# A change to a kernel

A Trainium2 kernel in raw Bass. Each change is traced through the code before it is run; then its result is given, and at the end why.

## The inputs

From the reference program:

~~~python
kernel_name = 'mk_prb_d2_jaxref_r4_68b412'
~~~

The reference program's inputs, by name, type and shape:

~~~text
L0_attn_x: float32 [2, 1024, 512]
L0_attn_W_q: float32 [512, 512]
L0_attn_W_k: float32 [512, 128]
L0_attn_W_v: float32 [512, 128]
L0_attn_W_o: float32 [512, 512]
L0_ffn_W1: float32 [2048, 512]
L0_ffn_W2: float32 [512, 2048]
L0_ffn_W3: float32 [2048, 512]
L1_attn_Wq: float32 [512, 2048]
L1_attn_Wk: float32 [512, 512]
L1_attn_Wv: float32 [512, 512]
L1_attn_Wo: float32 [2048, 512]
L1_attn_lam: float32 [16]
L1_ffn_Wr: float32 [512, 32]
L1_ffn_Wg: float32 [32, 512, 352]
L1_ffn_Wu: float32 [32, 512, 352]
L1_ffn_Wd: float32 [32, 352, 512]
L1_ffn_Wsg: float32 [512, 1408]
L1_ffn_Wsu: float32 [512, 1408]
L1_ffn_Wsd: float32 [1408, 512]
L1_ffn_Wse: float32 [512, 1]
~~~

## The kernel

This version passes the check below. Parts that the changes do not touch are left out, as marked.

~~~python
from contextlib import ExitStack
import numpy as np
import concourse.bass as bass
from concourse import mybir
F32 = mybir.dt.float32
F32R = mybir.dt.float32r
U32 = mybir.dt.uint32
ALU = mybir.AluOpType
ACT = mybir.ActivationFunctionType
AX = mybir.AxisListType
P = 128
BATCH, SEQ, D = 2, 1024, 512
T = BATCH * SEQ
NT = T // P
KD = D // P
CH = 512
NC = T // CH
# ... lines 18 to 21 left out
QB = SEQ // P
UN0 = QT0 * HPT
F0 = 2048
H1, KV1, HD1, SUB = 16, 4, 128, 64
WINDOW = 128
NEG = -1e30
E, TOPK, CAP, F1, FS = 32, 4, 64, 352, 1408
SLOTS = E * CAP
FT1 = (F1 + P - 1) // P
F1R = F1 - (FT1 - 1) * P
CREDIT = 64
OOB = 1 << 20
SIGNALS = {
    "p0": "w proj read cos sin rotated hi lo v_rows v_taken",
    "h0": "k_loaded q_loaded0 q_loaded1 const peaks max neg neg_rows shift scored exps weighed rec normed "
          "o_taken y added",
    "f0": "raw hi split up sig gated hidden hid_hi parts y added x_hi x_lo",
    "h1": "w wo kvw proj cos sin roped scores masked negmax exps recip2 coef cleared mixed den recipd qproj relu probs "
          "turned pt pv ot y added vrows vtaken lam qdone",
    "f1": "raw hi split up sig gated hidden hid_hi parts y added x_hi x_lo",
    "e": "wloaded0 wloaded1 wloaded2 wloaded3 xloaded0 xloaded1 xt xt_s up sig gated hidden y y_s stored0 stored1 "
         "zeroed",
}
def ds(start, n):
    return bass.ds(start, n)
def shape_constants():
    pos = np.arange(SEQ, dtype=np.float32)
    half = HD0 // 2
    freq = np.float32(1.0) / np.power(np.float32(10000.0), np.arange(half, dtype=np.float32) / np.float32(half))
    ang = pos[:, None] * freq[None, :].astype(np.float32)
    c, s = np.cos(ang).astype(np.float32), np.sin(ang).astype(np.float32)
    cos0 = np.tile(np.repeat(c.T, 2, axis=0), (HPT, 1))
    sgn = np.tile(np.array([-1.0, 1.0], np.float32), P // 2)[:, None]
    sin0 = np.tile(np.repeat(s.T, 2, axis=0), (HPT, 1)) * sgn
    inv = np.float32(1.0) / np.power(np.float32(10000.0), np.arange(0, HD1, 2, dtype=np.float32) / np.float32(HD1))
    ang1 = pos[:, None] * inv[None, :].astype(np.float32)
    cos1 = np.tile(np.cos(ang1).astype(np.float32).T, (2, 1))
    sin1 = np.tile(np.sin(ang1).astype(np.float32).T, (2, 1))
# ... lines 60 to 63 left out
    band = np.concatenate([np.where(k > q, 0.0, NEG), np.where(k <= q, 0.0, NEG)], axis=1)
    before = (q < k).astype(np.float32)
    misc = np.concatenate([np.eye(P), h, band, before, np.ones((P, P))], axis=1)
    expert = np.tile(np.arange(E, dtype=np.float32), (P, NT, 1)).reshape(P, NT * E)
    f = np.float32
    return {"rope0": np.ascontiguousarray(np.concatenate([cos0, sin0], axis=1), f),
            "rope1": np.ascontiguousarray(np.concatenate([cos1, sin1], axis=1), f),
            "misc": np.ascontiguousarray(misc, f),
            "blocks": np.ascontiguousarray(np.eye(P // 4, CH // P).repeat(P, axis=1), f), "expert": np.ascontiguousarray(expert, f)}
def build(nc, ins, out):
    consts = {k: nc.inline_tensor(v, name="c_" + k) for k, v in shape_constants().items()}
    consts = {k: (v if isinstance(v, bass.AP) else v.ap()) for k, v in consts.items()}
    xe_dram = nc.dram_tensor("xe_dram", [SLOTS, D], F32).ap()
    ye_dram = nc.dram_tensor("ye_dram", [SLOTS, D], F32).ap()
    with ExitStack() as top:
        used = {}
        def sb(ctx, name, shape, dt=F32):
            used[name] = used.get(name, 0) + 1
            return ctx.enter_context(nc.sbuf_tensor(name if used[name] == 1 else f"{name}_{used[name]}", shape, dt))
        def sem(name):
            return top.enter_context(nc.semaphore(name))
        bank = top.enter_context(nc.psum_tensor("bank", [P, 8, 512], F32))
        X = sb(top, "X", [P, NT, D])
        xnT = sb(top, "xnT", [P, KD, T])
        misc = sb(top, "misc", [P, 6 * P])
        ident, had, band = misc[:, 0:P], misc[:, P:2 * P], misc[:, 2 * P:4 * P]
        before, ones = misc[:, 4 * P:5 * P], misc[:, 5 * P:6 * P]
        env = dict(nc=nc, ins=ins, out=out, sb=sb, sem=sem, bank=bank, X=X, xnT=xnT, ident=ident, had=had,
                   band=band, before=before, ones=ones, consts=consts, misc=misc, xe=xe_dram, ye=ye_dram)
        env.update({kind: {n: sem(f"{kind}_{n}") for n in names.split()} for kind, names in SIGNALS.items()})
        layer_norm(env, "0", first=True)
        attention0(env)
        feed_forward0(env)
        with ExitStack() as moe:
            r = dict(slot=sb(moe, "slot", [P, NT, TOPK], U32), wk=sb(moe, "wk", [P, NT, TOPK]),
                     gshared=sb(moe, "gshared", [P, NT]))
            with ExitStack() as rows:
# ... lines 101 to 108 stand in the diff
def layer_norm(env, tag, first=False, rows=None):
    nc, X, xnT, bank, ident = env["nc"], env["X"], env["xnT"], env["bank"], env["ident"]
    sem = env["sem"]
    x_loaded = sem("ln_x" + tag)
    stats_done, aggr_done, var_done, sd_done, rstd_done = (sem(f"ln_{n}{tag}") for n in
                                                           ("stats", "aggr", "var", "sd", "rstd"))
    xn_ready, xt_ready, xt_taken = (sem(f"ln_{n}{tag}") for n in ("xn", "xt", "taken"))
    QL = 4
    with ExitStack() as ctx:
        stats = env["sb"](ctx, "ln_stats" + tag, [P, NT, 6])
        mv = env["sb"](ctx, "ln_mv" + tag, [P, NT, 2])
        sd = env["sb"](ctx, "ln_sd" + tag, [P, 2, NT])
        xn = rows if rows is not None else env["sb"](ctx, "ln_xn" + tag, [P, 2, D])
        slots = NT if rows is not None else 2
        block = ctx.enter_context(nc.Block())
        if first:
            @block.gpsimd
            def _(pool):
                for kind in SIGNALS:
                    for s in env[kind].values():
                        pool.sem_inc(s, CREDIT)
            @block.sync
            def _(sp):
                src = env["ins"]["L0_attn_x"].rearrange("b (n p) d -> p (b n) d", p=P)
                sp.dma_start(env["misc"][:, :], env["consts"]["misc"]).then_inc(x_loaded, 16)
                for c in range(QL):
                    n = NT // QL
                    sp.dma_start(X[:, c * n:(c + 1) * n, :], src[:, c * n:(c + 1) * n, :]).then_inc(x_loaded, 16)
                sp.wait_ge(x_loaded, 16 * (QL + 1))
# ... lines 138 to 157 left out
        def _(pe):
            if first:
                pe.wait_ge(x_loaded, 16 * (QL + 1))
            for n in range(NT):
                pe.wait_ge(xn_ready, n + 1)
                if n >= 4:
                    pe.wait_ge(xt_taken, n - 3)
                for k in range(KD):
                    mm = pe.transpose(bank[:, n % 4, k * P:(k + 1) * P], xn[:, n % slots, k * P:(k + 1) * P], ident)
                mm.then_inc(xt_ready, 1)
        @block.scalar
        def _(act):
            act.wait_ge(var_done, 1)
            act.activation(sd[:, 1, :], sd[:, 0, :], ACT.Sqrt).then_inc(sd_done, 1)
            for n in range(NT):
                act.wait_ge(xt_ready, n + 1)
                act.activation(xnT[:, :, n * P:(n + 1) * P], bank[:, n % 4, :].rearrange("p (k t) -> p k t", k=KD),
                               ACT.Copy).then_inc(xt_taken, 1)
def wait(engine, signal, count):
    engine.wait_ge(signal, count + CREDIT)
def attention0(env):
    nc, sb, ins = (env[k] for k in ("nc", "sb", "ins"))
    NF = QT0 + 2
    with ExitStack() as ctx:
# ... lines 182 to 184 left out
        for b in range(BATCH):
            with ExitStack() as c2:
                w = sb(c2, "wqkv", [P, KD, NF * P])
                rope = sb(c2, "rope0", [P, 2, SEQ])
                project0(env, c2, b, t, w, rope, NF)
            heads0(env, b, t)
def project0(env, ctx, b, t, w, rope, NF):
    nc, xnT, bank, ident, sb, ins, S = (env[k] for k in ("nc", "xnT", "bank", "ident", "sb", "ins", "p0"))
# ... lines 193 to 201 left out
    with nc.Block() as block:
        @block.sync
        def _(sp):
            for c0, c1, name in ((0, D, "W_q"), (D, D + P, "W_k"), (D + P, D + 2 * P, "W_v")):
                sp.dma_start(w[:, :, c0:c1], ins["L0_attn_" + name].rearrange("(k p) n -> p k n", p=P)).then_inc(S["w"], 16)
            sp.dma_start(rope[:, :, :], env["consts"]["rope0"].rearrange("p (a s) -> p a s", a=2)).then_inc(S["w"], 16)
            if b == 0:
                sp.dma_start(t["wo"][:, :, :], ins["L0_attn_W_o"].rearrange("(k p) n -> p k n", p=P)).then_inc(S["w"], 16)
            wait(sp, S["w"], loaded)
        @block.tensor
        def _(pe):
            wait(pe, S["w"], loaded)
            with pe.Fori(0, HALVES) as h:
                for f in range(NF):
                    wait(pe, S["read"], turn(h, NF) + f - (1 if f < NF - 4 else 3))
                    for k in range(KD):
                        mm = pe.matmul(bank[:, f % 4, :], w[:, k, f * P:(f + 1) * P],
                                       xnT[:, k, ds(h * CH + b * SEQ, CH)], start=(k == 0), stop=(k == KD - 1))
                    mm.then_inc(S["proj"], 1)
                wait(pe, S["read"], turn(h, NF) + NF)
                wait(pe, S["v_taken"], turn(h, 1))
                for s in range(CH // P):
                    mm = pe.transpose(bank[:, 6, s * P:(s + 1) * P], vT[:, s * P:(s + 1) * P], ident)
                mm.then_inc(S["v_rows"], 1)
        @block.vector
        def _(dve):
            wait(dve, S["w"], loaded)
            with dve.Fori(0, HALVES) as h:
                for f in range(NF):
                    wait(dve, S["proj"], turn(h, NF) + f + 1)
# ... lines 232 to 237 left out
                    dve.tensor_tensor(direct[:, f % 2, :], bank[:, f % 4, :], rope[:, 0, ds(h * CH, CH)],
                                      ALU.mult).then_inc(S["cos"], 1)
# ... lines 240 to 242 left out
                    dve.tensor_tensor(swapped[:, f % 2, :], swapped[:, f % 2, :], rope[:, 1, ds(h * CH, CH)],
                                      ALU.mult).then_inc(S["sin"], 1)
                    wait(dve, S["sin"], n + 1)
# ... lines 246 to 254 left out
        def _(act):
            with act.Fori(0, HALVES) as h:
                for f in range(NR):
                    wait(act, S["rotated"], turn(h, NR) + f + 1)
                    act.activation(parts(f, h)[0], rot[:, f % 2, :], ACT.Copy).then_inc(S["hi"], 1)
                wait(act, S["v_rows"], turn(h, 1) + 1)
                act.activation(t["v"][:, ds(h * (CH // P), CH // P), :, :],
                               bank[:, 6, :].rearrange("p (s j d) -> p s j d", j=KV0, d=HD0),
                               ACT.Copy).then_inc(S["v_taken"], 1)
        @block.gpsimd
        def _(pool):
            with pool.Fori(0, HALVES) as h:
                for f in range(NR):
                    wait(pool, S["hi"], turn(h, NR) + f + 1)
                    hi, lo = parts(f, h)
                    pool.tensor_tensor(lo, rot[:, f % 2, :], hi.bitcast(F32), ALU.subtract).then_inc(S["lo"], 1)
def heads0(env, b, t):
    nc, X, bank, ident, ones, sb, S = (env[k] for k in ("nc", "X", "bank", "ident", "ones", "sb", "h0"))
    scale = float(HD0) ** -0.5
    CHUNKS, SUBS, STEPS = SEQ // CH, CH // P, QB // 2
# ... lines 275 to 277 left out
    PAIRS = UN0 // 2
    with ExitStack() as ctx:
        qp = sb(ctx, "q_parts", [P, 2 * GROUP, CH], F32R)
        kp = sb(ctx, "k_parts", [P, KV0, SEQ], F32R)
        probs = sb(ctx, "probs", [P, 2, 2, 2, CH])
# ... lines 283 to 286 left out
        oT = sb(ctx, "oT", [P, KD, CH])
# ... lines 288 to 290 left out
        with nc.Block() as block:
            @block.sync
            def _(sp):
                sp.dma_start(blocks[R:, :, :], env["consts"]["blocks"].rearrange("p (s q) -> p s q", s=SUBS)).then_inc(
                    S["k_loaded"], 16)
                for j in range(KV0):
                    for r, part in enumerate(("k_hi", "k_hi", "k_lo")):
                        sp.dma_start(kp[HD0 * r:HD0 * (r + 1), j, :].bitcast(F32),
                                     t[part][HD0 * j:HD0 * (j + 1), :].bitcast(F32)).then_inc(S["k_loaded"], 16)
                with sp.Fori(0, CHUNKS) as c:
                    for g in range(QT0):
                        wait(sp, S["scored"], at(c, UN0 * STEPS) + (g - 1) * GROUP * STEPS)
                        for j in range(GROUP):
                            for r, part in enumerate(("q_hi", "q_lo", "q_hi")):
                                sp.dma_start(qp[HD0 * r:HD0 * (r + 1), g % 2 * GROUP + j, :].bitcast(F32),
                                             t[part][HD0 * j:HD0 * (j + 1), g, ds(c * CH, CH)].bitcast(F32)).then_inc(
                                    S[f"q_loaded{g % 2}"], 16)
            @block.gpsimd
            def _(pool):
                pool.memset(kp[R:, :, :].bitcast(F32), 1.0).then_inc(S["const"], 1)
                wait(pool, S["const"], 2 * b + 1)
                pool.memset(neg[:, :, :], 0.0).then_inc(S["const"], 1)
# ... lines 313 to 448 left out
            def _(act):
                with act.Fori(0, CHUNKS) as c:
# ... lines 451 to 454 left out
                    for w in range(PAIRS):
                        for s in range(STEPS):
                            for x in range(2):
# ... lines 458 to 460 left out
                                act.activation(probs[:, x, s % 2, :, :], bank[:, 2 + 2 * x:4 + 2 * x, :], ACT.Exp,
                                               scale=scale).then_inc(S["exps"], 1)
# ... lines 463 to 465 left out
def swiglu(env, tag, block, ctx, tiles, gate_up, wd, ready, ready_value, scale=None, gate=None):
    nc, sb, X, xnT, bank, S = (env[k] for k in ("nc", "sb", "X", "xnT", "bank", "f" + tag))
    SUBS, G, PER = CH // P, 2, 4
# ... lines 469 to 501 left out
    def _(sp):
        load(sp, 0, G)
        def emit(i, sizes, last):
            for a, size, first, nxt in plan(i, sizes, last):
                if nxt:
                    load(sp, *nxt[1:])
        turns(sp, emit)
# ... lines 509 to 594 left out
    def _(pool):
        low(pool, 0, 0, G)
        def emit(i, sizes, last):
            for a, size, first, nxt in plan(i, sizes, last):
                if nxt:
                    low(pool, nxt[1], nxt[0], nxt[2])
        turns(pool, emit)
# ... lines 602 to 640 left out
def feed_forward0(env):
    nc, bank, had, sem, sb, ins = (env[k] for k in ("nc", "bank", "had", "sem", "sb", "ins"))
    HT = F0 // P
    CW = 128
    with ExitStack() as ctx:
# ... lines 646 to 648 left out
        with ExitStack() as c2:
            ping = sb(c2, "ping", [P, HT, CW])
            pong = sb(c2, "pong", [P, HT, CW])
            with nc.Block() as block:
                @block.sync
                def _(sp):
                    for q in range(4):
                        sp.dma_start(w2[:, 4 * q:4 * q + 4, :], ins["L0_ffn_W2"].rearrange(
                            "(h p) d -> p h d", p=P)[:, 4 * q:4 * q + 4, :]).then_inc(loaded[q], 16)
                @block.tensor
                def _(pe):
                    for c in range(D // CW):
                        if c:
                            pe.wait_ge(flat, 4 * c)
                        for q in range(4):
                            pe.wait_ge(loaded[q], 16)
                            mm = pe.matmul(bank[:, q, :], had, w2[:, 4 * q:4 * q + 4, c * CW:(c + 1) * CW],
                                           start=True, stop=True)
                            mm.then_inc(raw, 1)
                @block.scalar
                def _(act):
                    for c in range(D // CW):
                        if c:
                            act.wait_ge(bf, 8 * c)
                        for q in range(4):
                            act.wait_ge(raw, 4 * c + q + 1)
                            act.activation(ping[:, 4 * q:4 * q + 4, :],
                                           bank[:, q, :].rearrange("p (a n) -> p a n", n=CW),
                                           ACT.Copy).then_inc(flat, 1)
                @block.vector
                def _(dve):
                    for c in range(D // CW):
# ... lines 681 to 683 left out
                        for st in range(4):
                            h = 1 << st
                            src = bufs[st].rearrange("p (g two h) n -> p g two h n", two=2, h=h)
# ... lines 687 to 697 left out
        with nc.Block() as block:
            swiglu(env, "0", block, ctx, HT, (ins["L0_ffn_W1"], ins["L0_ffn_W3"]), w2, bf, 8 * (D // CW),
                   scale=float(F0) ** -0.5)
def route(env, r):
    nc, xnT, bank, ident, sem, sb, ins = (env[k] for k in ("nc", "xnT", "bank", "ident", "sem", "sb", "ins"))
    W = E + 1
    loaded, lgT, lgT_s, lg, lg_s, cnt, chain, ex = (sem("r_" + n) for n in
                                                    ("loaded", "lgT", "lgTs", "lg", "lgs", "cnt", "chain", "exp"))
    with ExitStack() as ctx:
# ... lines 707 to 718 left out
        exps = sb(ctx, "exps", [P, NT, TOPK])
# ... lines 720 to 722 left out
        with nc.Block() as block:
            @block.sync
            def _(sp):
                sp.dma_start(wr[:, :, 0:E], ins["L1_ffn_Wr"].rearrange("(k p) n -> p k n", p=P)).then_inc(loaded, 16)
                sp.dma_start(wr[:, :, E:W], ins["L1_ffn_Wse"].rearrange("(k p) n -> p k n", p=P),
                             allow_slow_non_contiguous=True).then_inc(loaded, 16)
                sp.dma_start(iota[:, :, :], env["consts"]["expert"].rearrange("p (n e) -> p n e", e=E)).then_inc(loaded, 16)
                sp.wait_ge(loaded, 48)
            @block.tensor
            def _(pe):
# ... lines 733 to 746 left out
                pe.matmul(bank[:, 6, :], env["before"], mask[:, :, :], start=True, stop=True).then_inc(lg, 1)
                pe.matmul(bank[:, 7, :], env["ones"], mask[:, :, :], start=True, stop=True).then_inc(lg, 1)
            @block.scalar
            def _(act):
                for c in range(NC):
                    act.wait_ge(lgT, c + 1)
                    act.activation(logT[:, c * CH:(c + 1) * CH], bank[0:W, c, :], ACT.Copy).then_inc(lgT_s, 1)
                for g in range(2):
                    act.wait_ge(lg, 2 * (g + 1))
                    act.activation(log[:, 8 * g:8 * g + 8, :],
                                   bank[:, 4 + g, 0:8 * W].rearrange("p (n e) -> p n e", e=W),
                                   ACT.Copy).then_inc(lg_s, 1)
                act.wait_ge(ex, 1)
                act.activation(exps[:, :, :], slotf[:, :, :], ACT.Exp).then_inc(lg_s, 1)
                act.wait_ge(lg_s, 3)
                act.activation(r["gshared"][:, :], log[:, :, E], ACT.Sigmoid).then_inc(lg_s, 1)
            @block.vector
            def _(dve):
# ... lines 765 to 778 left out
                step(dve.tensor_tensor(slotf[:, :, :], top[:, :, 0:TOPK],
                                       top[:, :, 0:1].to_broadcast([P, NT, TOPK]), ALU.subtract))
                dve.sem_inc(ex, 1)
                for k in range(TOPK):
# ... lines 783 to 788 left out
                dve.wait_ge(lg, NC + 2)
# ... lines 790 to 795 left out
                step(dve.tensor_tensor(tmp[:, :, :], tmp[:, :, :], base[:, :, :], ALU.add))
                step(dve.scalar_tensor_tensor(out=slotv[:, :, :], in0=iota[:, :, :], scalar=float(CAP),
                                              in1=tmp[:, :, :], op0=ALU.mult, op1=ALU.add))
                dve.wait_ge(lg_s, 3)
                for k in range(TOPK):
                    step(dve.tensor_tensor(tmp[:, :, :], hot[:, k], slotv[:, :, :], ALU.mult))
                    step(dve.tensor_reduce(slotf[:, :, k], tmp[:, :, :], AX.X, ALU.add))
                step(dve.tensor_copy(r["slot"][:, :, :], slotf[:, :, :]))
                step(dve.tensor_scalar(ok[:, :, :], slotf[:, :, :], float(SLOTS), None, ALU.is_lt))
                step(dve.tensor_reduce(sums[:, 0, :], exps[:, :, :], AX.X, ALU.add))
                step(dve.reciprocal(sums[:, 1, :], sums[:, 0, :]))
# ... lines 807 to 836 stand in the diff
    scale = float(SUB) ** -0.5
    UN = 2 * NT
    S = env["h1"]
    with ExitStack() as ctx:
        wq = sb(ctx, "wq1", [P, KD, 2 * P])
        wo = sb(ctx, "wo1", [P, 2, D])
        wk = sb(ctx, "wk1", [P, KD, 2 * P])
        q = sb(ctx, "q1", [P, 2, T])
        k_ = sb(ctx, "k1", [P, 2, T])
        v = sb(ctx, "v1", [P, NT, 2 * P])
        rope = sb(ctx, "rope1", [P, 2, SEQ])
        lam = sb(ctx, "lam", [P, H1])
        tr = sb(ctx, "tr", [P, 4, CH])
        ms = sb(ctx, "ms", [P, 4, 2, 2 * P])
        mix = sb(ctx, "mix", [P, 4, 2 * P])
# ... lines 852 to 930 stand in the diff
        x, y, op, o = (first, second, ALU.subtract, out1) if half == 0 else (second, first, ALU.add, out2)
        dve.tensor_tensor(tr[:, 2 * half, :], x, cos, ALU.mult)
        dve.tensor_tensor(tr[:, 2 * half + 1, :], y, sin, ALU.mult).then_inc(S[pa], 1)
        wait(dve, S[pa], at(done + half + 1))
        last = dve.tensor_tensor(o, tr[:, 2 * half, :], tr[:, 2 * half + 1, :], op)
        if half == 1:
            last.then_inc(S[pc], 1)
def attention1_pairs(env, block, S, g, PAIRS, UN, scale, wq, wo, q, k_, v, rope, lam, tr, ms, mix, pt, oT, sm):
    nc, X, xnT, bank, ident, band, sem, ins = (env[k] for k in ("nc", "X", "xnT", "bank", "ident", "band", "sem",
                                                                "ins"))
    def base(i, per):
        return i * per + g * PAIRS * per
    UC = UN // NC
    def pairs(engine, emit):
        with engine.Fori(0, PAIRS - 1) as i:
            emit(i, False)
        emit(PAIRS - 1, True)
# ... lines 948 to 950 left out
    def _(sp):
        wq_v = ins["L1_attn_Wq"].rearrange("(k p) n -> p k n", p=P)
        wo_v = ins["L1_attn_Wo"].rearrange("(h p) n -> p h n", p=P)
        sp.dma_start(wq[:, :, :], wq_v[:, :, g * PAIRS * 2 * P:(g * PAIRS + 1) * 2 * P]).then_inc(S["w"], 16)
        def fill(i, last):
            if not last:
                col = sp.snap(i * 2 * P + (g * PAIRS + 1) * 2 * P)
                wait(sp, S["qproj"], base(i, NC) + NC)
                sp.dma_start(wq[:, :, :], wq_v[:, :, ds(col, 2 * P)]).then_inc(S["w"], 16)
            head = i * 2 + g * PAIRS * 2
            head = head if last else sp.snap(head)
            wait(sp, S["y"], base(i, NT))
            sp.dma_start(wo[:, :, :], wo_v[:, ds(head, 2), :]).then_inc(S["wo"], 16)
        pairs(sp, fill)
    @block.tensor
    def _(pe):
        def queries(c, first_bank, part):
            a = part // 2
            for k in (part % 2 * 2, part % 2 * 2 + 1):
                mm = pe.matmul(bank[:, first_bank + a, :], wq[:, k, a * P:(a + 1) * P],
                               xnT[:, k, c * CH:(c + 1) * CH], start=(k == 0), stop=(k == KD - 1))
            if part == 3:
                mm.then_inc(S["qproj"], 1)
        wait(pe, S["w"], base(0, 16) + 16)
        for c in range(NC):
            if c > 1 or g:
                wait(pe, S["roped"], base(0, NC) + c - 1)
            for part in range(4):
                queries(c, 4 if c % 2 == 0 else 0, part)
        wait(pe, S["roped"], base(0, NC) + NC)
        def fill(i, last):
            def scores(u):
                n, h = u // 2, u % 2
                k0, kn = keys(n)
                rows = slice(SUB * h, SUB * (h + 1))
                if u % 8 == 0:
                    wait(pe, S["roped"], base(i, NC) + n // 4 + 1)
                wait(pe, S["masked"], base(i, UN) + u - 1)
# ... lines 989 to 991 left out
                mm.then_inc(S["scores"], 1)
            def turn(u):
                kn = keys(u // 2)[1]
                wait(pe, S["probs"], base(i, UN) + u + 1)
                wait(pe, S["pt"], base(i, UN) + u - 1)
# ... lines 997 to 999 left out
            def weigh(u):
                n, h = u // 2, u % 2
                k0, kn = keys(n)
                wait(pe, S["pt"], base(i, UN) + u + 1)
                wait(pe, S["ot"], base(i, UN) + u - 1)
# ... lines 1005 to 1008 left out
            def project(n):
                if n == 0:
                    wait(pe, S["wo"], base(i, 16) + 16)
                wait(pe, S["ot"], base(i, UN) + 2 * n + 2)
# ... lines 1013 to 1017 left out
            for s in range(UN + 6):
# ... lines 1019 to 1026 left out
                c, part = s // UC - 1, s % UC
                if not last and c >= 0 and part < 4:
                    if c == 0 and part == 0:
                        wait(pe, S["w"], base(i, 16) + 32)
                    if part == 0:
                        wait(pe, S["roped"], base(i, NC) + NC + c)
# ... lines 1033 to 1035 left out
    def _(dve):
        def turn_queries(i, c, first_bank, halves):
            wait(dve, S["qproj"], base(i, NC) + c + 1)
            wait(dve, S["roped"], base(i, NC) + c)
# ... lines 1040 to 1043 left out
        if g:
            wait(dve, S["scores"], base(0, UN))
        for c in range(NC):
            turn_queries(0, c, 4 if c % 2 == 0 else 0, (0, 1))
        def fill(i, last):
            def mask(u):
                kn = keys(u // 2)[1]
                w = kn * P
                wait(dve, S["mixed"], base(i, UN) + u - 3)
                wait(dve, S["scores"], base(i, UN) + u + 1)
                dve.memset(sm[:, u % 4, 11:12], 0.0).then_inc(S["cleared"], 1)
# ... lines 1055 to 1058 left out
                m.then_inc(S["masked"], 1)
            def combine(u):
# ... lines 1061 to 1063 left out
                wait(dve, S["exps"], base(i, UN) + u + 1)
                dve.reciprocal(b[:, 6:7], b[:, 5:6]).then_inc(S["recip2"], 1)
                wait(dve, S["recip2"], base(i, UN) + u + 1)
                dve.scalar_tensor_tensor(out=b[:, 7:8], in0=b[:, 4:5], scalar=b[:, 6:7],
                                         in1=nlam(i, h), op0=ALU.mult, op1=ALU.mult).then_inc(S["coef"], 1)
                wait(dve, S["coef"], base(i, UN) + u + 1)
                wait(dve, S["turned"], base(i, UN) + u - 3)
                dve.scalar_tensor_tensor(out=mix[:, u % 4, 0:w], in0=ms[:, u % 4, 1, 0:w], scalar=b[:, 7:8],
                                         in1=ms[:, u % 4, 0, 0:w], op0=ALU.mult, op1=ALU.add).then_inc(S["mixed"], 1)
            def normalise(u):
                w = keys(u // 2)[1] * P
                b = sm[:, u % 4, :]
                wait(dve, S["relu"], base(i, UN) + u + 1)
                dve.scalar_tensor_tensor(out=b[:, 9:10], in0=b[:, 4:5], scalar=1e-6, in1=b[:, 8:9],
                                         op0=ALU.mult, op1=ALU.add).then_inc(S["den"], 1)
                wait(dve, S["den"], base(i, UN) + u + 1)
                dve.reciprocal(b[:, 10:11], b[:, 9:10]).then_inc(S["recipd"], 1)
# ... lines 1081 to 1103 left out
    def _(act):
        def fill(i, last):
            for s in range(UN + 5):
                if s < UN:
# ... lines 1108 to 1110 left out
                    for a in range(2):
                        ex = act.activation(ms[:, u % 4, a, 0:w], ms[:, u % 4, a, 0:w], ACT.Exp,
                                            scale=-1.0, bias=sm[:, u % 4, a:a + 1], accum_out=sm[:, u % 4, 4 + a:5 + a])
# ... lines 1114 to 1120 left out
                if 3 <= s < UN + 3:
                    u = s - 3
                    w = keys(u // 2)[1] * P
                    wait(act, S["turned"], base(i, UN) + u + 1)
                    wait(act, S["pv"], base(i, UN) + u - 1)
                    act.activation(pt[:, u % 2, 0:w], bank[:, 2 + u % 2, 0:w], ACT.Copy).then_inc(S["pt"], 1)
                if s >= 5:
                    u = s - 5
                    n, h = u // 2, u % 2
                    wait(act, S["pv"], base(i, UN) + u + 1)
                    wait(act, S["y"], base(i, NT) + n - 1)
                    act.activation(oT[:, n % 2, h, :], bank[:, 2 + u % 2, 2 * P:3 * P], ACT.Copy).then_inc(S["ot"], 1)
        pairs(act, fill)
def feed_forward1(env, r):
    nc, sem, sb, ins = (env[k] for k in ("nc", "sem", "sb", "ins"))
    HT = FS // P
    with ExitStack() as ctx:
        loaded = sem("f1_loaded")
        wd = sb(ctx, "wsd", [P, HT, D])
        with nc.Block() as block:
            @block.gpsimd
            def _(pool):
                pool.dma_start(wd[:, :, :], ins["L1_ffn_Wsd"].rearrange("(h p) d -> p h d", p=P)).then_inc(loaded, 16)
                pool.wait_ge(loaded, 16)
# ... lines 1145 to 1147 left out
def experts(env):
    nc, bank, ident, sb, ins, S = (env[k] for k in ("nc", "bank", "ident", "sb", "ins", "e"))
    FP = FT1 * P
    NB = 4
    FULL = (FT1 - 1) * P
    with ExitStack() as ctx:
# ... lines 1154 to 1161 left out
        with nc.Block() as block:
            @block.gpsimd
            def _(pool):
                pool.memset(wg[:, :, :, F1:], 0.0).then_inc(S["zeroed"], 1)
                pool.memset(wu[:, :, :, F1:], 0.0).then_inc(S["zeroed"], 1)
                wait(pool, S["zeroed"], 2)
                pool.memset(wd[F1R:, :, FT1 - 1, :], 0.0).then_inc(S["zeroed"], 1)
            @block.sync
            def _(sp):
                with sp.Fori(0, E // NB) as i:
                    pair = [sp.snap(i * NB * CAP + p * P) for p in range(NB // 2)]
                    expert = [sp.snap(i * NB + j) for j in range(NB)]
                    for j in range(NB):
                        if j % 2 == 0:
                            wait(sp, S["xt"], i * (NB // 2) + j // 2 - 1)
                            sp.dma_start(xr[:, j // 2, :], env["xe"][ds(pair[j // 2], P), :]).then_inc(
# ... lines 1178 to 1189 left out
            def _(pe):
                wait(pe, S["zeroed"], 3)
# ... lines 1192 to 1227 left out
            def _(act):
                with act.Fori(0, E // NB) as i:
                    rows = [act.snap(i * NB * CAP + j * CAP) for j in range(NB)]
# ... lines 1231 to 1235 left out
                    def store(j):
                        wait(act, S["y"], i * NB + j + 1)
                        wait(act, S[f"stored{j % 2}"], i * (NB // 2) * 16 + (j // 2) * 16)
                        act.activation(ys[:, j % 2, :], bank[0:CAP, 4 + j % 2, :], ACT.Copy).then_inc(S["y_s"], 1)
                        wait(act, S["y_s"], i * NB + j + 1)
                        act.dma_start(env["ye"][ds(rows[j], CAP), :], ys[:, j % 2, :]).then_inc(S[f"stored{j % 2}"], 16)
# ... lines 1242 to 1249 left out
            def _(dve):
                with dve.Fori(0, E // NB) as i:
                    def rows(p):
                        wait(dve, S["xt"], i * (NB // 2) + p + 1)
                        wait(dve, S["up"], i * NB + 2 * p - 2)
                        dve.tensor_copy(xT[:, p], bank[:, p, :].rearrange("p (k c) -> p k c", k=KD)).then_inc(S["xt_s"], 1)
                    rows(0)
                    for j in range(NB):
# ... lines 1258 to 1260 left out
                        u = bank[:, 2 + j % 2, FT1 * CAP:2 * FT1 * CAP].rearrange("p (t c) -> p t c", c=CAP)
                        dve.tensor_tensor(hT[:, j % 2], g, sg[:, j % 2], ALU.mult).then_inc(S["gated"], 1)
                        wait(dve, S["gated"], i * NB + j + 1)
                        dve.tensor_tensor(hT[:, j % 2], u, hT[:, j % 2], ALU.mult).then_inc(S["hidden"], 1)
                        if j == 0:
                            rows(1)
def combine(env, r):
    nc, X, sem, sb = (env[k] for k in ("nc", "X", "sem", "sb"))
    G = 4
    cleared, got, used, stored = sem("c_clear"), [sem(f"c_got{s}") for s in range(G)], sem("c_used"), sem("c_stored")
    out_v = env["out"].rearrange("b (n p) d -> p (b n) d", p=P)
# ... lines 1272 to 1293 stand in the diff
                        if k:
                            dve.wait_ge(used, TOPK * n + k)
                        dve.scalar_tensor_tensor(out=X[:, n, :], in0=y[:, n % G, k, :], scalar=r["wk"][:, n, k:k + 1],
                                                 in1=X[:, n, :], op0=ALU.mult, op1=ALU.add).then_inc(used, 1)
            @block.sync
            def _(sp):
                for n in range(NT):
                    sp.wait_ge(used, TOPK * (n + 1))
                    sp.dma_start(out_v[:, n, :], X[:, n, :]).then_inc(stored, 16)
                sp.wait_ge(stored, 16 * NT)
_INS = ['L0_attn_x', 'L0_attn_W_q', 'L0_attn_W_k', 'L0_attn_W_v', 'L0_attn_W_o', 'L0_ffn_W1', 'L0_ffn_W2',
        'L0_ffn_W3', 'L1_attn_Wq', 'L1_attn_Wk', 'L1_attn_Wv', 'L1_attn_Wo', 'L1_attn_lam', 'L1_ffn_Wr', 'L1_ffn_Wg',
        'L1_ffn_Wu', 'L1_ffn_Wd', 'L1_ffn_Wsg', 'L1_ffn_Wsu', 'L1_ffn_Wsd', 'L1_ffn_Wse']
def _lay_out(name, a):
# ... lines 1308 to 1312 left out
    if name == "L1_attn_Wk":
# ... lines 1314 to 1317 left out
def kernel(**inputs):
# ... lines 1319 to 1324 left out
    for name in _INS:
        a = _lay_out(name, _np.asarray(inputs[name]))
        arrays[f"in_{name}_dram"] = a
        args[name] = nc.dram_tensor(f"in_{name}_dram", a.shape, _mybir.dt.from_np(a.dtype), kind="ExternalInput").ap()
    out = nc.dram_tensor("out_0_dram", (BATCH, SEQ, D), F32, kind="ExternalOutput").ap()
# ... lines 1330 to 1332 left out
~~~

## The check

Each version is built for the chip and then run in the instruction-level simulator with its race detector on. The run must end, and the outputs must be finite and agree with the reference within bounds. A version can fail by a data race, a semaphore race, a deadlock, NaN or inf, wrong values, a read of memory that it has not written, or a refusal by the build. The simulator fills memory that was never written with NaN and refuses most reads of bytes that still belong to an earlier tile.

## Change 1, to the kernel above

~~~diff
--- before.py
+++ after.py
@@ -101,8 +101,7 @@
                 r["xn"] = sb(rows, "xn_rows", [P, NT, D])
                 layer_norm(env, "1", rows=r["xn"])
                 route(env, r)
-                dispatch(env, r)
-            attention1(env)
+                attention1(env, r)
             feed_forward1(env, r)
             experts(env)
             combine(env, r)
@@ -807,30 +806,22 @@
                 step(dve.tensor_tensor(ok[:, :, :], ok[:, :, :], exps[:, :, :], ALU.mult))
                 for k in range(TOPK):
                     step(dve.tensor_tensor(r["wk"][:, :, k], ok[:, :, k], sums[:, 1, :], ALU.mult))
-def dispatch(env, r):
-    nc, sem, sb = (env[k] for k in ("nc", "sem", "sb"))
-    zeroed, sent, z = sem("d_zeroed"), sem("d_sent"), sem("d_z")
-    env["sent"] = sent
-    with ExitStack() as ctx:
-        zero = sb(ctx, "zero", [P, D])
-        with nc.Block() as block:
-            @block.gpsimd
-            def _(pool):
-                pool.memset(zero[:, :], 0.0).then_inc(z, 1)
-                pool.wait_ge(zeroed, 16 * SLOTS // P)
-                for n in range(NT):
-                    for k in range(TOPK):
-                        pool.indirect_dma_start(env["xe"], bass.IndirectOffsetOnAxis(ap=r["slot"][:, n, k:k + 1], axis=0),
-                                                r["xn"][:, n, :], None, bounds_check=SLOTS - 1,
-                                                oob_is_err=False).then_inc(sent, 16)
-                pool.wait_ge(sent, 16 * NT * TOPK)
-            @block.sync
-            def _(sp):
-                sp.wait_ge(z, 1)
-                for m in range(SLOTS // P):
-                    sp.dma_start(env["xe"][m * P:(m + 1) * P, :], zero[:, :]).then_inc(zeroed, 16)
-                sp.wait_ge(zeroed, 16 * SLOTS // P)
-def attention1(env):
+def dispatch(env, r, block, zero):
+    zeroed, sent, z = env["sem"]("d_zeroed"), env["sem"]("d_sent"), env["sem"]("d_z")
+    @block.gpsimd
+    def _(pool):
+        pool.memset(zero[:, :], 0.0).then_inc(z, 1)
+        pool.wait_ge(z, 1)
+        for m in range(SLOTS // P):
+            pool.dma_start(env["xe"][m * P:(m + 1) * P, :], zero[:, :]).then_inc(zeroed, 16)
+        pool.wait_ge(zeroed, 16 * SLOTS // P)
+        for n in range(NT):
+            for k in range(TOPK):
+                pool.indirect_dma_start(env["xe"], bass.IndirectOffsetOnAxis(ap=r["slot"][:, n, k:k + 1], axis=0),
+                                        r["xn"][:, n, :], None, bounds_check=SLOTS - 1,
+                                        oob_is_err=False).then_inc(sent, 16)
+        pool.wait_ge(sent, 16 * NT * TOPK)
+def attention1(env, r):
     nc, X, xnT, bank, ident, band, sem, sb, ins = (env[k] for k in ("nc", "X", "xnT", "bank", "ident", "band", "sem",
                                                                     "sb", "ins"))
     PAIRS = H1 // 4
@@ -852,79 +843,79 @@
         pt = sb(ctx, "pt1", [P, 2, 2 * P])
         oT = sb(ctx, "oT1", [P, 2, 2, P])
         sm = sb(ctx, "sm1", [P, 4, 12])
-        wv = wk
-        with nc.Block() as block:
-            @block.sync
-            def _(sp):
-                sp.dma_start(rope[:, :, :], env["consts"]["rope1"].rearrange("p (a s) -> p a s", a=2)).then_inc(S["lam"], 16)
-                sp.dma_start(lam[:, :], ins["L1_attn_lam"].partition_broadcast(P)).then_inc(S["lam"], 16)
-                wait(sp, S["lam"], 32)
-            @block.vector
-            def _(dve):
+        zero = sb(ctx, "zero", [P, D])
+        wv = wq
+        for g in range(2):
+            with nc.Block() as block:
+                @block.sync
+                def _(sp):
+                    for name, w in (("L1_attn_Wk", wk), ("L1_attn_Wv", wv)):
+                        sp.dma_start(w[:, :, :], ins[name].rearrange("(k p) n -> p k n", p=P)[
+                            :, :, 2 * P * g:2 * P * (g + 1)]).then_inc(S["kvw"], 16)
+                        if g == 0 and w is wk:
+                            sp.dma_start(rope[:, :, :], env["consts"]["rope1"].rearrange(
+                                "p (a s) -> p a s", a=2)).then_inc(S["lam"], 16)
+                            sp.dma_start(lam[:, :], ins["L1_attn_lam"].partition_broadcast(P)).then_inc(S["lam"], 16)
+                project_keys_values(env, block, S, g, wk, wv, k_, v, rope, lam, tr)
+            with nc.Block() as block:
+                if g == 0:
+                    dispatch(env, r, block, zero)
+                attention1_pairs(env, block, S, g, PAIRS, UN, scale, wq, wo, q, k_, v, rope, lam, tr, ms, mix, pt,
+                                 oT, sm)
+def project_keys_values(env, block, S, g, wk, wv, k_, v, rope, lam, tr):
+    nc, xnT, bank, ident = (env[k] for k in ("nc", "xnT", "bank", "ident"))
+    STEPS = [(part, c) for part in range(2) for c in range(NC)]
+    before, rounds = 2 * NC * g, NC * g
+    @block.tensor
+    def _(pe):
+        def rows(c):
+            wait(pe, S["qdone"], before + NC + c + 1)
+            if c or g:
+                wait(pe, S["vtaken"], rounds + c)
+            for s in range(CH // P):
+                for a in range(2):
+                    mm = pe.transpose(bank[:, 4 + s // 2, (s % 2) * 2 * P + a * P:(s % 2) * 2 * P + (a + 1) * P],
+                                      tr[:, 2 * (c % 2) + a, s * P:(s + 1) * P], ident)
+            mm.then_inc(S["vrows"], 1)
+        for n, (part, c) in enumerate(STEPS):
+            if c == 0:
+                wait(pe, S["kvw"], 32 * g + 16 * (part + 1))
+            if n >= 2 or g:
+                wait(pe, S["qdone"], before + n - 1)
+            for a in range(2):
+                for k in range(KD):
+                    mm = pe.matmul(bank[:, 2 * (n % 2) + a, :], (wv if part else wk)[:, k, a * P:(a + 1) * P],
+                                   xnT[:, k, c * CH:(c + 1) * CH], start=(k == 0), stop=(k == KD - 1))
+            mm.then_inc(S["proj"], 1)
+            if part and c:
+                rows(c - 1)
+        rows(NC - 1)
+    @block.vector
+    def _(dve):
+        for n, (part, c) in enumerate(STEPS):
+            if g == 0 and n == 0:
                 wait(dve, S["lam"], 32)
                 dve.tensor_scalar(lam[:, :], lam[:, :], -1.0, None, ALU.mult).then_inc(S["lam"], 1)
-                wait(dve, S["lam"], 33)
-        for g in range(2):
-            for part in range(2):
-                src = ins["L1_attn_Wk" if part == 0 else "L1_attn_Wv"]
-                with nc.Block() as block:
-                    n0 = (2 * g + part)
-                    project_rope(env, block, S, "k" if part == 0 else "v", n0, g,
-                                 src.rearrange("(k p) n -> p k n", p=P)[:, :, 2 * P * g:2 * P * (g + 1)],
-                                 wk, k_, v, rope, tr)
-            with nc.Block() as block:
-                attention1_pairs(env, block, S, g, PAIRS, UN, scale, wq, wo, q, k_, v, rope, lam, tr, ms, mix, pt,
-                                 oT, sm)
-def project_rope(env, block, S, kind, n0, g, src, wk, k_, v, rope, tr):
-    nc, xnT, bank, ident = (env[k] for k in ("nc", "xnT", "bank", "ident"))
-    rounds = NC * g
-    @block.sync
-    def _(sp):
-        sp.dma_start(wk[:, :, :], src).then_inc(S["kvw"], 16)
-        wait(sp, S["kvw"], 16 * (n0 + 1))
-    @block.tensor
-    def _(pe):
-        wait(pe, S["kvw"], 16 * (n0 + 1))
-        for c in range(NC):
-            if c >= 2 or n0:
-                wait(pe, S["qdone"], n0 * NC + c - 1)
-            for a in range(2):
-                for k in range(KD):
-                    mm = pe.matmul(bank[:, 2 * (c % 2) + a, :], wk[:, k, a * P:(a + 1) * P],
-                                   xnT[:, k, c * CH:(c + 1) * CH], start=(k == 0), stop=(k == KD - 1))
-            mm.then_inc(S["proj"], 1)
-            if kind == "v":
-                wait(pe, S["qdone"], n0 * NC + c + 1)
-                if c or g:
-                    wait(pe, S["vtaken"], rounds + c)
-                for s in range(CH // P):
-                    for a in range(2):
-                        mm = pe.transpose(bank[:, 4 + s // 2, (s % 2) * 2 * P + a * P:(s % 2) * 2 * P + (a + 1) * P],
-                                          tr[:, a, s * P:(s + 1) * P], ident)
-                mm.then_inc(S["vrows"], 1)
-    @block.vector
-    def _(dve):
-        for c in range(NC):
-            wait(dve, S["proj"], n0 * NC + c + 1)
-            if c or n0:
-                wait(dve, S["qdone"], n0 * NC + c)
-            if kind == "v":
-                if c or g:
-                    wait(dve, S["vrows"], rounds + c)
-                dve.tensor_copy(tr[:, 0:2, :], bank[:, 2 * (c % 2):2 * (c % 2) + 2, :]).then_inc(S["qdone"], 1)
+            wait(dve, S["proj"], before + n + 1)
+            if n or g:
+                wait(dve, S["qdone"], before + n)
+            if part:
+                if c > 1 or g:
+                    wait(dve, S["vrows"], rounds + c - 1)
+                dve.tensor_copy(tr[:, 2 * (c % 2):2 * (c % 2) + 2, :], bank[:, 2 * (n % 2):2 * (n % 2) + 2, :]).then_inc(
+                    S["qdone"], 1)
             else:
-                rotate(dve, S, bank[:, 2 * (c % 2), :], bank[:, 2 * (c % 2) + 1, :],
+                rotate(dve, S, bank[:, 2 * (n % 2), :], bank[:, 2 * (n % 2) + 1, :],
                        k_[:, 0, c * CH:(c + 1) * CH], k_[:, 1, c * CH:(c + 1) * CH],
                        rope[:, 0, (c % 2) * CH:(c % 2 + 1) * CH], rope[:, 1, (c % 2) * CH:(c % 2 + 1) * CH], tr,
                        (rounds + c) * 2, lambda n: n)
-    if kind == "v":
-        @block.scalar
-        def _(act):
-            for c in range(NC):
-                wait(act, S["vrows"], rounds + c + 1)
-                act.activation(v[:, c * 4:(c + 1) * 4, :],
-                               bank[:, 4:6, :].rearrange("p a (s n) -> p (a s) n", n=2 * P),
-                               ACT.Copy).then_inc(S["vtaken"], 1)
+    @block.scalar
+    def _(act):
+        for c in range(NC):
+            wait(act, S["vrows"], rounds + c + 1)
+            act.activation(v[:, c * 4:(c + 1) * 4, :],
+                           bank[:, 4:6, :].rearrange("p a (s n) -> p (a s) n", n=2 * P),
+                           ACT.Copy).then_inc(S["vtaken"], 1)
 def rotate(dve, S, first, second, out1, out2, cos, sin, tr, done, at, names=("cos", "qdone"), halves=(0, 1)):
     pa, pc = names
     for half in halves:
@@ -1272,22 +1263,21 @@
     with ExitStack() as ctx:
         y = sb(ctx, "cy", [P, G, TOPK, D])
         with nc.Block() as block:
-            @block.scalar
-            def _(act):
-                pass
             @block.gpsimd
             def _(pool):
                 for n in range(NT):
                     if n >= G:
                         pool.wait_ge(used, TOPK * (n - G + 1))
-                    pool.memset(y[:, n % G], 0.0).then_inc(cleared, 1)
-                    pool.wait_ge(cleared, n + 1)
+                    else:
+                        pool.wait_ge(cleared, n + 1)
                     for k in range(TOPK):
                         pool.indirect_dma_start(y[:, n % G, k, :], None, env["ye"],
                                                 bass.IndirectOffsetOnAxis(ap=r["slot"][:, n, k:k + 1], axis=0),
                                                 bounds_check=SLOTS - 1, oob_is_err=False).then_inc(got[n % G], 16)
             @block.vector
             def _(dve):
+                for n in range(G):
+                    dve.memset(y[:, n], 0.0).then_inc(cleared, 1)
                 for n in range(NT):
                     dve.wait_ge(got[n % G], 16 * TOPK * (n // G + 1))
                     for k in range(TOPK):
~~~

### Trace

1. The diff, hunk by hunk.
 - `build`: `dispatch` and `attention1` merge; `attention1(env, r)` now runs while `xn_rows` is still allocated.
 - `dispatch`: its own Block and its sync function go. Pool clears `zero`, DMAs it to `xe`, then scatters. Semaphores `d_z`, `d_zeroed`, `d_sent`; `env["sent"]` goes.
 - `attention1`: adds `zero`, sets `wv = wq`, and uses one Block per g for keys and values. Sync issues Wk, rope, lam and Wv; dispatch shares the g=0 pairs Block.
 - `project_keys_values`: replaces `project_rope`; banks 0-5, `tr` halves, and semaphores kvw, proj, qdone, vrows, vtaken, lam.
 - `combine`: the empty scalar function goes. The clearing of `cy` moves to Vector and happens once per slot, for four slots.

2. Space, per partition. X 32768 + xnT 32768 + misc 3072 = 68608. The moe tiles take 576 and `xn_rows` 32768. Attention1: three 4096 weights (12288), q/k/v 49152, rope 8192, lam 64, tr 8192, ms 8192, mix 4096, pt 2048, oT 2048, sm 192, zero 2048, which is 96512. The total is 198464 bytes against about 212992 usable, so it fits.

3. Dispatch. `pool.memset(zero...)` increments z and `pool.wait_ge(z, 1)` precedes the 16 clearing DMAs (2048/128). `zeroed` must reach 256 before the first scatter, which is the full total. `sent` reaches 16*64 = 1024 and is waited on before the Block ends. Could the pairs code overwrite `xn` or `slot` meanwhile? The printed pairs lines touch wq, wo, q, tr, ms, mix, pt, oT and sm; neither is among them, and `rows` is still open. `slot` was written in route's Block, which has closed. No printed line reads `env["sent"]`.

4. Combine. Vector clears y[0..3], so `cleared` goes 1..4. Pool for n=0 waits 1 and for n=3 waits 4. For n=4 it waits used >= 4*(1), meaning slot 0's four reads are done; n=15 waits 48, covering tile 11. Does an out-of-range slot at n >= 4 now expose stale rows? They would be rows of an earlier tile, or the first zeros, hence finite. `ok` is `slotf < SLOTS`, multiplied into `wk`, so the weight is 0 and the product is 0. `got[n % G]` is waited on at its full 64 per round. That suspicion closes.

5. Reuse of wq as wv. At g=0 wq is loaded with Wv, read by PE in steps n=4..7, then reloaded with Wq in the next Block. At g=1 Wv overwrites wq after the pairs Block. That Block issues 1+3 wq loads and PE's waits reach the fourth (`base(i,16)+32` at i=2 is 64), so no Wq DMA is left in flight. No clash.

6. PSUM and `tr`. Step n writes banks 2*(n%2) and +1 after qdone >= before+n-1: n=2 needs 1, n=7 needs 6, which releases the step two earlier. `rows(c)` waits qdone before+4+c+1: c=0 needs 5, c=3 needs 8. It needs vtaken c before rewriting banks 4-5. Vector's c=2 copy rewrites tr[0:2] after vrows >= 1, from rows(0); c=3 needs 2. Could this lock? PE issues rows(0) after step n=5, which needs only qdone 4, and rows(0) needs qdone 5 from Vector's n=4, which waits proj 5. For n=6 Vector waits vrows 1, already ahead in PE order. For g=1, before=8 and rounds=4: c=0 waits vrows 3 and c=1 waits 4, both met earlier. No lock.

7. lam. Two DMAs raise `lam` by 32, and Vector waits for the full 32 before using lam or rope. The in-place negation is read only in the later pairs Block. The removed `wait(sp, S["lam"], 32)` is replaced by Vector's wait. Ordered.

8. kvw. Sync runs `for name, w in (("L1_attn_Wk", wk), ("L1_attn_Wv", wv))`, each `sp.dma_start(...).then_inc(S["kvw"], 16)`. No wait lies between the two. The old code had one load per Block, with `wait(sp, S["kvw"], 16 * (n0 + 1))`; that wait and the Block boundary went with it. PE at n=0, g=0 does `wait(pe, S["kvw"], 32 * g + 16 * (part + 1))`, that is 16 above the credit, then reads `wk`. Can increments of the Wv load help meet that 16? The Trainium skill's page on DMA says each of the up to 16 engines posts its own +1 as its share lands, and that completion is not FIFO per issuing engine. It also says that two in-flight DMAs sharing a semaphore can satisfy the first one's threshold early. Here Wk could have 12 of its shares landed and Wv 4: kvw reads 16 and PE multiplies by a `wk` partly not landed.

9. Does anything else order them? At g=0 the rope and lam DMAs sit between the two issues, on another semaphore, and issue order is not completion. At g=1 Wk and Wv are adjacent; PE waits 48 while both are in flight from 32. The second wait, 32 or 64, is a full total and sound. Only part 0's wait is ambiguous, in both rounds. Elsewhere in the kernel overlapping loads get separate semaphores: `q_loaded0/1`, `loaded[q]`, `got[n % G]`.

10. Weighing. Dispatch, combine, space, banks and `tr` all close. The exception is PE's first kvw wait, whose threshold can be met by increments of two different unordered DMAs. The race detector should name that wait in the first key/value Block, before any value is compared. The stale read of `wk` behind it is the same fault seen as data, and is only possible, not certain. The forecast is a semaphore race on kvw.

Verdict before the run: it fails with a semaphore race (chance of passing: 17 in 100).

### Result

The version failed with a semaphore race.

~~~text
SemaphoreRace: PE (I-9502) waits for semaphore $142 h1_kvw >= 80, which can be met by SP (I-9495) (incremented it to 80) and also by SP (I-9498) (incremented it to 96): on hardware the wait may pass after either.
~~~

## Trying a fix

Step 8 found it: `h1_kvw` >= 80 is `CREDIT` 64 plus 16, PE's first wait at g=0. I-9495 is the Wk load, I-9498 the Wv load (to 96). Wv must be issued only after Wk's full count, in both rounds; no semaphore is added.

~~~diff
--- before.py
+++ after.py
@@ -851,4 +851,6 @@
                 def _(sp):
                     for name, w in (("L1_attn_Wk", wk), ("L1_attn_Wv", wv)):
+                        if w is wv:
+                            wait(sp, S["kvw"], 32 * g + 16)
                         sp.dma_start(w[:, :, :], ins[name].rearrange("(k p) n -> p k n", p=P)[
                             :, :, 2 * P * g:2 * P * (g + 1)]).then_inc(S["kvw"], 16)
~~~

Sync waits for 80 at g=0 and 112 at g=1 before issuing Wv, so Wv's increments come after every increment that PE's part 0 wait counts. Rope and lam are still issued before that wait, and Wv can still overlap the key steps. The wait depends only on Wk's DMA, so it cannot lock. Counts and space stay as they were. What remains is a fault hidden behind the first, in dispatch or combine. Chance of passing: 85 in 100.

The patched version passed the check.

The run confirms that the race on `h1_kvw` is gone and that no second fault shows in the simulator; the patched version was not run on a chip. The patch cures the fault but adds more order than needed: Wk and Wv no longer load together. "Wv must be issued only after" is too strong, since a semaphore for each would do, and so would PE waiting for both loads before part 0. "depends only on Wk's DMA" fails at g=1, where 112 also counts g=0's loads, already landed.

## Why change 1 failed

The deciding rule is on the Trainium skill's DMA page: each load's engines post their own increments, issue order does not order the completion of two DMAs in flight together, and a later load's increments can fill an earlier one's count. Before the change, each key or value Block issued one `kvw` load, and its sync function ended with `wait(sp, S["kvw"], 16 * (n0 + 1))`. On a chip, PE could multiply by a partly landed `wk`.

The trace in hindsight. The forecast was right. Step 8 decided it, and step 9 narrowed it to part 0's wait in both rounds; the message shows the one at g=0.

Step 9 is false where it says "Elsewhere in the kernel overlapping loads get separate semaphores": `project0` puts three weight loads and the rope load on `S["w"]`, plus W_o at b == 0, and route puts three loads on `loaded`. In route the printed wait, `sp.wait_ge(loaded, 48)`, takes the full total, which is what makes sharing sound; the count in `project0`, `loaded`, is set in left-out lines.

Step 3's list of what the printed pairs lines touch is inexact: it omits `xnT` and `bank`, and `q` and `tr` stand there only as arguments. Its conclusion about `xn` and `slot` is better drawn from the call, which does not pass `r` to `attention1_pairs`. Step 7's claim about where lam is read rests partly on left-out lines.

To carry over. When a change lets two DMAs be in flight together on one semaphore, check every wait below their full total: it can be met by increments of the later one. The later DMA is safe when its increments are ordered after that wait, or after the increments that the wait counts.
